# Graph aggregation, linear attention and top-1 mixture-of-experts layer

A Trainium2 kernel in raw Bass, and a series of changes to it. Each change is traced through the code, then its result is given.

The kernel normalises 49 tiles of 128 nodes, sums neighbour rows per tile by one-hot matmuls into `pA`, adds a linear-attention result, and routes each node to one of eight experts. Each engine has its own program, and semaphores with running counts order the programs. `step(t)` handles aggregation, routing and expert work, while the attention of 49 query tiles is spread over the first 13 steps as `tick(i)`, with `TICK0[t]` as the first tick of step `t`. In a tick, PE computes the divisor into `pT` and the next query into `pQ`, ACT copies the divisor to `dn` and applies the feature functions, and DVE forms `qf` in `queries`, `qn` in `shares` and the output in `result`. `pT` is also where PE turns the aggregated sums that ACT's `columns(t)` copies out.

## The inputs

The reference program's inputs, by name, type and shape:

~~~text
x: float32 [6250, 256]
src: int32 [100000]
dst: int32 [100000]
L0_gnn_W: float32 [256, 256]
L0_gnn_b: float32 [256]
L0_mix_wq: float32 [256, 256]
L0_mix_bq: float32 [256]
L0_mix_wk: float32 [256, 256]
L0_mix_bk: float32 [256]
L0_mix_wv: float32 [256, 256]
L0_mix_bv: float32 [256]
L0_mix_wo: float32 [256, 256]
L0_mix_bo: float32 [256]
L0_ffn_gate_w: float32 [256, 8]
L0_ffn_gate_b: float32 [8]
L0_ffn_w1: float32 [8, 256, 1024]
L0_ffn_b1: float32 [8, 1024]
L0_ffn_w2: float32 [8, 1024, 256]
L0_ffn_b2: float32 [8, 256]
~~~

## The kernel

This version passes the check below. Parts that the changes do not touch are left out, as marked.

~~~python
from contextlib import ExitStack
import concourse.bass as bass
from concourse import mybir
F32 = mybir.dt.float32
F16 = mybir.dt.float16
I32 = mybir.dt.int32
ALU = mybir.AluOpType
ACT = mybir.ActivationFunctionType
AX = mybir.AxisListType.X
P = 128
D = 256
DK = D // P
DX = D + 1
DC = D - 1
HEADS = 8
HD = D // HEADS
HB = P // HD
N = 6250
NT = -(-N // P)
LAST = N - (NT - 1) * P
E = 100000
EC = -(-E // P)
G = 4
RQ = 7
FIRST = 4
RING = RQ * G
TRIPS = 2
BODY = TRIPS * RQ
IDX = BODY * G
HALF = IDX // 2
EQ = -(-EC // (G * BODY)) * BODY
TURNS = EQ // BODY
ECP = EQ * G
PACK = 256
EBLK = -(-ECP // P)
OQ = 4
EARLY = 4
NB = 4
BATCHES = -(-NT // NB)
ESTG = 1024
NX = 8
F = 1024
FC = F // P
CAP = 977
SLOTS = 1024
JOBS = SLOTS // P
ES = 16
ROWS = NX * ES * P
LO = 2048.0
ROW = D + 4
C_RSTD, C_NMR, C_PRB, C_TOK = D, D + 1, D + 2, D + 3
RB = 6
RING_X = -(-(RQ - FIRST) * G * D // DX) - 1
LAG = RQ - 2
KB = 4
HALF_B = NB // 2
TICKS = [t for t in range(RING_X, NT) if t % 3]
BEHIND = 2
T0 = 8
LEAD = 3
END = NT + BEHIND
J0 = END - T0
PLANNED = J0 + LEAD
JB = 4
TICKS_OF = (8, 7, 5, 5, 4, 4, 4, 3, 2, 2, 2, 2, 2)
TICK0 = [sum(TICKS_OF[:t]) for t in range(len(TICKS_OF) + 1)]
ATT = len(TICKS_OF)
assert TICK0[-1] == NT + 1 and ATT > T0 + 1
FB = 4
PB = 8
GW = D + NX
BIG = 1.0e6
EPS = 1e-5
PAD_DST = 100000.0
MAGIC = 1.5 * 2.0 ** 23
def gps_block(nc, x, src, dst, gnn_w, gnn_b, wq, bq, wk, bk, wv, bv, wo, bo,
              gate_w, gate_b, w1, b1, w2, b2, out):
    table = nc.dram_tensor("table", [NT * P, 2 * D], F16).ap()
    rows = nc.dram_tensor("rows", [ROWS, ROW], F32).ap()
# ... lines 80 to 83 left out
    with ExitStack() as ctx:
        def sb(name, shape, dt=F32):
            return ctx.enter_context(nc.sbuf_tensor(name, shape, dt))
        def bank(name):
            return ctx.enter_context(nc.psum_tensor(name, [P, 512], F32))
        def sem(name):
            return ctx.enter_context(nc.semaphore(name))
# ... lines 91 to 94 left out
        def upper_of(n):
            upper[0] += n
            assert upper[0] <= NX * FC * D
            return w2s[:, upper[0] - n:upper[0]]
# ... lines 99 to 120 left out
        def part_of(n):
            at[0] += n
            assert at[0] <= x0 + NT * DX, at[0] - x0 - NT * DX
            return shared[:, at[0] - n:at[0]]
# ... lines 125 to 223 left out
        S = {n: sem(n) for n in names}
# ... lines 225 to 228 left out
            def __init__(self, eng, s, at=0):
                self.eng, self.s, self.n, self.at = eng, s, 0, at
            def __call__(self, ins):
                ins.then_inc(self.s, 1)
                self.n += 1
                self.eng.wait_ge(self.s, self.at + self.n)
            def mark(self, ins):
                ins.then_inc(self.s, 1)
                self.n += 1
            def wait(self):
                self.eng.wait_ge(self.s, self.at + self.n)
        def hold(eng, name):
            eng.sem_inc(S[name], 1)
        def batch_tiles(i):
            return range(i * NB, min(i * NB + NB, NT))
        def edge_f(a):
            return edges[:, a * ESTG:a * ESTG + EBLK * P].rearrange("p (b e) -> p b e", e=P)
        def turned(t):
            return (pD, pA)[t % 2][:, 0:D]
        def keys_ps(t):
            return (pT, pQ, pX, pY)[t % KB][:, 0:GW]
        def normed(eng, t):
            i, j = t // NB, t % NB
            if j < HALF_B:
                eng.wait_ge(S["ln_xn"], i * HALF_B + j + 1)
            else:
                eng.wait_ge(S["ln_xv"], i * HALF_B + j - HALF_B + 1)
        def load_plan(eng, j, k):
            tile = eng.value_load(planw[0:1, bass.ds(j % PB, 1)], min_val=0, max_val=(NX - 1) * ES + JOBS)
            return tile if k == 0 else eng.snap(tile // ES)
        @block.sync
        def _(sp):
            def load_x(i):
                t0, n = i * NB, len(batch_tiles(i))
                if n == NB:
                    sp.dma_start(xall[:, t0:t0 + NB, 0:D], x_t[t0:t0 + NB, :, :].rearrange("t p d -> p t d")).then_inc(x_in[i], 16)
                else:
                    sp.wait_ge(S["x_pad"], 1)
                    sp.dma_start(xall[0:LAST, t0, 0:D], x[(NT - 1) * P:N, :]).then_inc(x_in[i], 16)
# ... lines 268 to 303 left out
            def load_res(i, last=False):
                sp.wait_ge(S["xo_ok"], i)
                hold(sp, "sp_hold")
                if last:
                    sp.dma_start(xres[0:LAST, :], x[(NT - 1) * P:N, :]).then_inc(S["xr_in"], 16)
                else:
                    sp.dma_start(xres, x_t[bass.ds(i, 1), :, :].rearrange("t p d -> p (t d)")).then_inc(S["xr_in"], 16)
# ... lines 311 to 325 left out
            def stored(t):
                sp.wait_ge(S["row_st"], t * 16 + 16)
                sp.sem_inc(S["row_stored"], 1)
# ... lines 329 to 348 left out
            def load_bias(j, first=False):
                e = load_plan(sp, j, 1)
                if not first:
                    sp.wait_ge(S["y_sb"], j)
                    hold(sp, "sp_hold")
                sp.dma_start(b2r, b2[bass.ds(e, 1), :].broadcast_to([P, D])).then_inc(S["b2_in"], 16)
            def load_out(e):
                sp.dma_start(w2s[:, bass.ds(e * FC * D, FC * D)].rearrange("p (c d) -> p c d", c=FC),
                             w2[bass.ds(e, 1), :, :].rearrange("e (c p) d -> p (e c) d", p=P)).then_inc(S["w_big"], 16)
            def step(t, rows=True, weights=True, bias=True, big=False):
                if not isinstance(t, int) or 1 <= t <= NT:
                    store_x1(t - 1, isinstance(t, int) and t == NT)
# ... lines 361 to 397 left out
        def _(g):
            g.memset(edges[:, 0:ESTG].bitcast(I32), int(PAD_DST)).then_inc(S["e_padded"], 1)
            g.memset(edges[:, ESTG:2 * ESTG].bitcast(I32), 0).then_inc(S["e_padded"], 1)
            g.memset(xall[:, NT - 1, 0:D], 0.0).then_inc(S["x_pad"], 1)
# ... lines 402 to 406 left out
            g.memset(zero16, 0.0).then_inc(S["consts"], 1)
            g.memset(eps[:, 0:1], EPS).then_inc(S["consts"], 1)
            g.iota(tok_i[:, :], [[P, NT]], base=0, channel_multiplier=1).then_inc(S["consts"], 1)
            g.memset(eps[:, 1:2], 1e-6).then_inc(S["consts"], 1)
            g.memset(xall[:, :, D:DX], 1.0).then_inc(S["consts"], 1)
            g.memset(tall[:, :, DC:D], 1.0).then_inc(S["consts"], 1)
# ... lines 413 to 443 left out
                def send(b):
                    g.indirect_dma_start(out[:, :], bass.IndirectOffsetOnAxis(ap=jtok[:, b:b + 1], axis=0),
                                         fin[:, b, :], None,
                                         bounds_check=N - 1, oob_is_err=False).then_inc(S["fin_sc"], 16)
# ... lines 448 to 453 left out
                def send(b):
                    g.indirect_dma_start(rows[:, :], bass.IndirectOffsetOnAxis(ap=row_at[:, b:b + 1], axis=0), rows_sb[:, b, :], None,
                                         bounds_check=ROWS - 1, oob_is_err=False).then_inc(S["scat_done"], 16)
# ... lines 457 to 461 left out
            def load_end(reg, t):
                g.load(reg, words[0:1, bass.ds(t, 1)])
                w = g.snap(reg)
                g.reg_mov(reg, w // PACK + w % PACK)
                g.reg_add(reg, reg, -1)
            def events(tile, tend, done_r, f):
                with g.While(lambda: g.snap(tend) < f - LAG):
                    event(g.snap(tile), done_r)
                    g.reg_add(tile, tile, 1)
                    load_end(tend, g.snap(tile) + BEHIND)
                g.sem_inc(S["pool_hold"], 1)
            def report(s, count):
                g.wait_ge(landed[s], count)
                g.sem_inc(S["relayed"], 1)
            def copy_idx(i, half):
                o = half * HALF
                g.tensor_copy(idx[:, o:o + HALF], src_t[:, bass.ds((i % TURNS) * IDX + o, HALF)]).then_inc(S["idx_ok"], 1)
# ... lines 479 to 521 left out
        def _(a):
# ... lines 523 to 527 left out
            a.dma_start(gws[:, :, :], gate_w.rearrange("(k p) n -> p k n", p=P)).then_inc(S["w_in"], 16)
            with nc.allow_non_contiguous_dma(reason="bias columns"):
                a.dma_start(gbias[:, :], bo.rearrange("(k p) -> p k", p=P)).then_inc(S["w_in"], 16)
            a.wait_ge(S["consts"], 10)
            def std_(i):
                t0, n = i * NB, len(batch_tiles(i))
                a.wait_ge(S["ln_stats"], i + 1)
                a.activation(std[:, t0:t0 + n], mv[:, t0:t0 + n, 1], ACT.Sqrt, bias=eps[:, 0:1]).then_inc(S["ln_std"], 1)
            def columns_out(t):
                a.wait_ge(S["xt_ps"], t + 1)
                a.activation(xts[:, t, :, :].rearrange("p k n -> p (k n)"), turned(t), ACT.Copy).then_inc(S["xt_sb"], 1)
            def high(t):
                normed(a, t)
                a.activation(tall[:, t, 0:DC], xall[:, t, 0:DC], ACT.Copy).then_inc(S["ln_hi"], 1)
            def low(t):
                a.wait_ge(S["ln_dif"], t + 1)
                a.activation(tall[:, t, D:D + DC], dif[:, t % NB, 0:DC], ACT.Copy, scale=LO).then_inc(S["ln_lo"], 1)
            std_(0)
            std_(1)
            for t in range(NT + 2):
                if t < NT:
                    high(t)
                    if t % NB == NB - 1 and t // NB + 2 < BATCHES:
                        std_(t // NB + 2)
                if 1 <= t < NT + 1:
# ... lines 553 to 559 left out
            def features(t, b):
                a.wait_ge(S["kb_ok"], t + 1)
                a.activation(kr[:, b, :], kb[:, b, :], ACT.Relu)
                a.activation(kb[:, b, :], kb[:, b, :], ACT.Exp).then_inc(S["ke_ok"], 1)
            a.wait_ge(S["kv_used"], KB)
            for t in range(NT):
                if t >= KB:
                    a.wait_ge(S["kv_used"], t + 1)
                features(t, t % KB)
            a.wait_ge(S["kv_used"], NT + KB)
            for k in range(DK):
                ins = a.activation(gs[:, k, :], (pH0, pH1)[k][:, 0:DX], ACT.Copy)
            ins.then_inc(S["gs_ok"], 1)
            a.wait_ge(S["gt_ps"], 1)
            a.activation(gt[:, :, :].rearrange("p k n -> p (k n)"), pY[:, :], ACT.Copy)
            a.activation(ksr[0:1, :], pX[0:1, 0:D], ACT.Copy).then_inc(S["gt_ok"], 1)
            a.wait_ge(S["m_ps"], 1)
            for k in range(DK):
                a.activation(ms[:, k, :], (pQ, pT)[k][:, 0:GW], ACT.Copy).then_inc(S["ms_ok"], 1)
            def ready(t):
                a.wait_ge(S["agg_done"], t + 1)
                a.sem_inc(S["act_hold"], 1)
                if not isinstance(t, int) or t > 0:
                    a.wait_ge(S["rdeg_ok"], t)
                    a.sem_inc(S["act_hold"], 1)
                a.activation(ss, pA[:, :], ACT.Copy).then_inc(S["ah_ok"], 1)
            def query(i):
                a.wait_ge(S["q_ps"], i + 1)
                a.sem_inc(S["act_hold"], 1)
                for out_, f in ((qr, ACT.Relu), (qe, ACT.Exp)):
                    for k in range(DK):
                        ins = a.activation(out_[:, k * P:(k + 1) * P], pQ[:, k * P:(k + 1) * P], f, bias=bqs[:, k:k + 1])
                ins.then_inc(S["qe_ok"], 1)
            def tick(i):
                a.wait_ge(S["d_ps"], i + 1)
                a.sem_inc(S["act_hold"], 1)
                a.activation(dn, pT[:, 0:D], ACT.Identity, bias=eps[:, 1:2]).then_inc(S["dn_ok"], 1)
                if not isinstance(i, int) or i + 1 < NT:
                    query(i + 1)
            def ticks_of(t):
                lo, hi = TICK0[t], min(TICK0[t + 1], NT - 1)
                if lo < hi:
                    with a.Fori(lo, hi) as i:
                        tick(i)
                if lo <= NT - 1 < TICK0[t + 1]:
                    tick(NT - 1)
            def deviation(t):
                a.wait_ge(S["st_ok"], t + 1)
                a.activation(sd[:, 0:1], sc[:, 1:2], ACT.Sqrt, bias=eps[:, 0:1]).then_inc(S["sd_ok"], 1)
            def softmax(t):
                a.wait_ge(S["nmx_ok"], t + 1)
                a.activation(rows_sb[:, t % RB, C_TOK:C_TOK + 1].bitcast(I32), tok_i[:, bass.ds(t, 1)], ACT.Copy)
                a.activation(lg[:, 1, :], lg[:, 0, :], ACT.Exp, bias=sc[:, 4:5], scale=-1.0, accum_out=sc[:, 5:6]).then_inc(S["ex_ok"], 1)
            def job_rows(j):
                a.wait_ge(S["j_in"], j * 16 + 16)
                a.sem_inc(S["act_hold"], 1)
                a.activation(xj, jrow[:, j % JB, 0:D], ACT.Identity,
                             scale=jrow[:, j % JB, C_RSTD:C_RSTD + 1],
                             bias=jrow[:, j % JB, C_NMR:C_NMR + 1]).then_inc(S["xj_ok"], 1)
            def job_bias(j):
                a.wait_ge(S["b2_in"], j * 16 + 16)
                a.sem_inc(S["act_hold"], 1)
                a.activation(b2r, b2r, ACT.Copy, scale=jrow[:, j % JB, C_PRB:C_PRB + 1]).then_inc(S["b2_ok"], 1)
            def columns(t, node, job):
                a.wait_ge(S["t_ps"], t + 1)
                lo, hi = 0 if node else D, 2 * D if job else D
                a.activation(cols[:, lo:hi], pT[:, lo:hi], ACT.Copy).then_inc(S["t_sb"], 1)
            def hidden(j):
                e = load_plan(a, j, 1)
                for h, (name, ph) in enumerate((("h0_ps", pH0), ("h1_ps", pH1))):
                    a.wait_ge(S[name], j + 1)
                    for c in range(FC // 2):
                        ins = a.activation(hs[:, h * FC // 2 + c, :], ph[:, c * P:(c + 1) * P], ACT.Relu,
                                           bias=b1s[:, bass.ds(e * FC + h * FC // 2 + c, 1)])
                    ins.then_inc(S["h_sb"], 1)
            def step(t, turn=True, work=True, out_=True):
                inner = not isinstance(t, int)
                if inner or t < NT:
                    ready(t)
                if turn:
                    job_rows(t - T0 + 1)
                if inner or 1 <= t <= NT:
                    deviation(t - 1)
                if out_:
                    job_bias(t - T0 - 1)
                if work:
                    hidden(t - T0)
                columns(t, inner or t < NT, turn)
                if inner or 1 <= t <= NT:
                    softmax(t - 1)
                if not inner and t < ATT:
                    ticks_of(t)
            query(0)
# ... lines 653 to 655 left out
            step(T0, True, True, False)
            for t in range(T0 + 1, ATT):
                step(t)
            with a.Fori(ATT, NT - 1) as t:
                step(t)
            for t in range(NT - 1, END):
# ... lines 662 to 674 left out
        def _(pe):
            pe.wait_ge(S["ident_ok"], 2)
            def turn_edges(a):
                pe.wait_ge(S["e_f32"], a + 1)
                for b in range(EBLK):
                    o = ((pT, pQ), (pX, pY))[a][b // 4][:, (b % 4) * P:(b % 4 + 1) * P]
                    ins = pe.transpose(o, edge_f(a)[:, b, :], ident[:, :])
                ins.then_inc(S["e_ps"], 1)
# ... lines 683 to 720 left out
            for a in range(2):
                ins = pe.matmul(pT[0:1, a * 64:a * 64 + NT], lohi[:, a:a + 1], ident[0:NT, 0:NT], start=True, stop=True)
            ins.then_inc(S["e_rowps"], 1)
            pe.wait_ge(S["e_row"], 1)
            pe.matmul(pX[0:NT, 0:1], new_row[0:1, 0:NT], ident[0:1, 0:1], start=True, stop=True).then_inc(S["e_newps"], 1)
            pe.wait_ge(S["e_new"], 1)
            pe.matmul(pT[0:1, 0:NT], new_col[:, :], tri[0:NT, 0:NT], start=True, stop=True).then_inc(S["e_baseps"], 1)
            gp = (pH0, pH1)
            pe.wait_ge(S["xt_sb"], NT)
# ... lines 730 to 734 left out
            def project(t):
                if t >= KB:
                    pe.wait_ge(S["kb_ok"], t - KB + 1)
                for k in range(DK):
                    ins = pe.matmul(keys_ps(t), xts[:, t, k, :], wks[:, k, :], start=(k == 0), stop=(k == DK - 1))
                ins.then_inc(S["k_ps"], 1)
            def sum_keys(t, b, rows_n=P, last=False):
                pe.wait_ge(S["kk_ok"], t + 1)
                for k in range(DK):
                    ins = pe.matmul(gp[k][:, 0:DX], kr[0:rows_n, b, k * P:(k + 1) * P], xall[0:rows_n, t, :], start=False, stop=last)
                ins.then_inc(S["kv_used"], 1)
# ... lines 746 to 748 left out
            with pe.register("held") as at_r, pe.register("pair") as pair_r, pe.register("now") as now_r, pe.register("last") as last_r:
                pe.reg_mov(at_r, 0)
                pe.reg_mov(pair_r, 1)
                def load_span(t):
                    return pe.value_load(words[0:1, bass.ds(t, 1)], min_val=1, max_val=EQ * NT * PACK)
                def add(f, final):
# ... lines 755 to 758 left out
                    for j in range(G):
                        m = pe.matmul(pA[:, :], onehot[:, n % OQ, j, :], gathered[:, (f % RQ) * G + j, :], start=False,
                                      stop=final and j == G - 1)
                        if j == 0:
                            m.then_inc(S["oh_slots"], 1)
# ... lines 764 to 773 left out
                            pe.wait_ge(S["relayed"], f + 1)
                            pe.sem_inc(S["slots"], 1)
                        pe.sem_inc(S["pe_hold"], 1)
                    pe.matmul(pA[:, :], zero16, any16, start=True, stop=False)
                def sum_some():
                    now, last = pe.snap(now_r), pe.snap(last_r)
                    with pe.If(now < last):
                        add(now, False)
                        pe.reg_add(now_r, now_r, 1)
                        pe.sem_inc(S["pe_hold"], 1)
                def sum_rest():
                    now, last = pe.snap(now_r), pe.snap(last_r)
                    with pe.If(now < last):
                        with pe.Fori(now, last) as f:
                            add(f, False)
                        pe.sem_inc(S["pe_hold"], 1)
                    add(last, True)
                    pe.reg_mov(at_r, last)
                def query(i):
                    for m in range(DK):
                        for k in range(DK):
                            ins = pe.matmul(pQ[:, m * P:(m + 1) * P], wqs[:, k, m * P:(m + 1) * P],
                                            xts[:, bass.ds(i, 1), k, :].rearrange("p t n -> p (t n)"),
                                            start=(k == 0), stop=(k == DK - 1))
                    ins.then_inc(S["q_ps"], 1)
                def divisor():
                    for m in range(DK):
                        ins = pe.matmul(pT[:, m * P:(m + 1) * P], ks[:, m, :], qf[:, m * P:(m + 1) * P], start=True, stop=True)
                    ins.then_inc(S["d_ps"], 1)
                def attend():
                    for m in range(DK):
                        pe.matmul(pD[:, 0:GW], qn[:, m * P:(m + 1) * P], ms[:, m, :], start=(m == 0), stop=False)
                    pe.matmul(pD[:, 0:D], tri[0:1, :], bob[0:1, :], start=False, stop=True).then_inc(S["o_ps"], 1)
                def tick(i):
                    inner = not isinstance(i, int)
                    if inner or i < NT:
                        pe.wait_ge(S["qf_ok"], i + 1)
                        pe.sem_inc(S["pe_hold"], 1)
                        divisor()
                    if inner or i + 1 < NT:
                        query(i + 1)
                    if inner or i >= 2:
                        pe.wait_ge(S["xo_ok"], i - 1)
                        pe.sem_inc(S["pe_hold"], 1)
                    if not inner and i == NT:
                        pe.wait_ge(S["qn_ok"], NT)
                    if inner or i >= 1:
                        attend()
                    sum_some()
                def ticks_of(t):
                    pe.wait_ge(S["t_sb"], t + 1)
                    for i in range(TICK0[t], min(TICK0[t + 1], 2)):
                        tick(i)
                    lo, hi = max(TICK0[t], 2), min(TICK0[t + 1], NT - 1)
                    if lo < hi:
                        with pe.Fori(lo, hi) as i:
                            tick(i)
                    for i in range(max(TICK0[t], NT - 1), TICK0[t + 1]):
                        tick(i)
                def project_sum(t):
                    pe.wait_ge(S["t_sb"], t + 1)
                    pe.sem_inc(S["pe_hold"], 1)
                    if not isinstance(t, int) or t >= 1:
                        pe.wait_ge(S["px_free"], t)
                    for k in range(DK):
                        ins = pe.matmul(pX[:, 0:GW], st[:, k * P:(k + 1) * P], wgs[:, k, :], start=(k == 0), stop=(k == DK - 1))
                    return ins
                def count(t):
                    pe.wait_ge(S["oh_ok"], t + 1)
                    if isinstance(t, int) and t == NT - 1:
                        pe.wait_ge(S["px_free"], NT)
                    for c, m in ((GW, tri16), (GW + NX, ones16)):
                        pe.matmul(pX[:, c:c + NX], m, oh16[:, :], start=True, stop=False)
                        ins = pe.matmul(pX[:, c:c + NX], ones16, cnt16[:, :], start=False, stop=True)
                    return ins
                def expert(j):
                    e = load_plan(pe, j, 1)
                    if not isinstance(j, int) or j >= 1:
                        pe.wait_ge(S["y_sb"], j)
                        pe.sem_inc(S["pe_hold"], 1)
                    for c in range(FC):
                        if c % (FC // 2) == 0:
                            pe.wait_ge(S["h_sb"], j * 2 + (1 if c == 0 else 2))
                            pe.sem_inc(S["pe_hold"], 1)
                        ins = pe.matmul(pY[:, 0:D], hs[:, c, :], w2s[:, bass.ds(e * FC * D + c * D, D)], start=(c == 0), stop=(c == FC - 1))
                    ins.then_inc(S["y_ps"], 1)
                def hidden(j):
                    for h in range(2):
                        pe.wait_ge(S["w1b_in" if h else "w1a_in"], j * 16 + 16)
                        for c in range(FC // 2):
                            for k in range(DK):
                                ins = pe.matmul((pH0, pH1)[h][:, c * P:(c + 1) * P], w1b[:, h, k, c * P:(c + 1) * P],
                                                xjt[:, k * P:(k + 1) * P], start=(k == 0), stop=(k == DK - 1))
                        ins.then_inc(S["h1_ps" if h else "h0_ps"], 1)
                def turn_sums(t):
                    pe.wait_ge(S["ah_ok"], t + 1)
                    pe.sem_inc(S["pe_hold"], 1)
                    if isinstance(t, int) and 1 <= t <= ATT:
                        pe.wait_ge(S["dn_ok"], min(TICK0[t], NT))
                    for k in range(DK):
                        pe.matmul(pT[:, k * P:(k + 1) * P], ss[:, k * P:(k + 1) * P], ident[:, :], start=True, stop=False)
                        ins = pe.matmul(pT[:, k * P:(k + 1) * P], ss[:, D + k * P:D + (k + 1) * P], ident_lo[:, :], start=False, stop=True)
                    return ins
                def turn_rows(j):
                    pe.wait_ge(S["xj_ok"], j + 1)
                    pe.sem_inc(S["pe_hold"], 1)
                    for k in range(DK):
                        ins = pe.transpose(pT[:, D + k * P:D + (k + 1) * P], xj[:, k * P:(k + 1) * P], ident[:, :])
                    return ins
                def step(t, turn=True, work=True, out_=True):
                    inner = not isinstance(t, int)
                    if inner or 1 <= t <= NT:
                        ins = project_sum(t - 1)
                    else:
                        pe.wait_ge(S["t_sb"], t)
                    if inner or 2 <= t:
                        ins = count(t - 2)
                    if inner or t >= 1:
                        ins.then_inc(S["px_ps"], 1)
                    if out_:
                        expert(t - T0 - 1)
                    if work:
                        hidden(t - T0)
# ... lines 897 to 901 left out
                    if inner or t + 1 < NT:
                        sum_start(load_span(t + 1))
                        if not inner and t < ATT:
                            ticks_of(t)
                        sum_rest()
# ... lines 907 to 928 left out
                for k in range(DK):
                    if k == 0:
                        pe.wait_ge(S["w_more"], 16 * 5)
                    pe.matmul(pT[:, k * P:(k + 1) * P], bvs[0:1, k * P:(k + 1) * P], ksr[0:1, k * P:(k + 1) * P], start=True, stop=False)
                    for i in range(DK):
                        ins = pe.matmul(pT[:, k * P:(k + 1) * P], wvs[:, i, k * P:(k + 1) * P], gt[:, i, k * P:(k + 1) * P],
                                        start=False, stop=(i == DK - 1))
                ins.then_inc(S["kvt_ps"], 1)
                sum_some()
                pe.wait_ge(S["kvt_ok"], 1)
                for k in range(DK):
                    ins = pe.matmul((pQ, pT)[k][:, 0:GW], kvt[:, k, :], wos[:, k, :], start=True, stop=True)
                ins.then_inc(S["m_ps"], 1)
                sum_some()
# ... lines 943 to 950 left out
                pe.wait_ge(S["w_big"], 16 * NX)
                for t in range(T0 + 1, ATT):
                    step(t)
                with pe.Fori(ATT, NT - 1) as t:
                    step(t)
                for t in range(NT - 1, END):
# ... lines 957 to 959 left out
                with pe.Fori(0, n - 1) as i:
                    j = i + J0
                    expert(j - 1)
                    pe.wait_ge(S["t_sb"], i + END)
                    pe.sem_inc(S["pe_hold"], 1)
                    hidden(j)
                    turn_rows(j + 1).then_inc(S["t_ps"], 1)
                end = pe.value_load(last_job, min_val=J0, max_val=J0 + NX * JOBS)
                expert(n + (J0 - 2))
                pe.wait_ge(S["t_sb"], end + (END - J0))
                pe.sem_inc(S["pe_hold"], 1)
                hidden(end)
                expert(end)
        @block.vector
        def _(v):
# ... lines 975 to 984 left out
            def edge_values(a):
                v.wait_ge(S[("e_dst", "e_src")[a]], 48)
                v.tensor_copy(edge_f(a).rearrange("p b e -> p (b e)"), edge_f(a).bitcast(I32).rearrange("p b e -> p (b e)")).then_inc(S["e_f32"], 1)
            def edge_limits():
                v.wait_ge(S["e_f32"], 2)
                c.mark(v.tensor_reduce(cmin[:, :], edge_f(0), AX, ALU.min))
                c(v.tensor_reduce(cmax[:, :], edge_f(0), AX, ALU.max))
                c.mark(v.tensor_scalar(first_row[0:1, :], iota_row[0:1, 0:NX], float(ES * P), float(P), ALU.mult, ALU.add))
                c.mark(v.tensor_scalar(next_tile_[0:1, :], iota_row[0:1, 0:NX], float(ES), 1.0, ALU.mult, ALU.add))
            def edge_columns(a):
                v.wait_ge(S["e_ps"], a + 1)
                t = (dst_t, src_t)[a]
                b0, b1_ = ((pT, pQ), (pX, pY))[a]
                v.tensor_copy(t[:, 0:512], b0[:, :])
                v.tensor_copy(t[:, 512:ECP], b1_[:, 0:ECP - 512]).then_inc(S["e_copied"], 1)
            def moments(i):
                for j, t in enumerate(batch_tiles(i)):
                    ins = v.bn_aggr(mv[:, t, :], stats[:, i % 2, j, :])
                ins.then_inc(S["ln_stats"], 1)
            def rest(t):
                if t >= NB:
                    v.wait_ge(S["ln_lo"], t - NB + 1)
                v.wait_ge(S["ln_hi"], t + 1)
                v.tensor_tensor(dif[:, t % NB, 0:DC], xall[:, t, 0:DC], tall[:, t, 0:DC], ALU.subtract).then_inc(S["ln_dif"], 1)
# ... lines 1009 to 1016 left out
            def last_row():
                v.wait_ge(S["w_in"], 16 * 7)
                c.mark(v.tensor_tensor(wgs[:, 0, 0:D], wgs[:, 0, 0:D], w_last, ALU.subtract))
                c(v.tensor_tensor(wgs[0:P - 1, 1, 0:D], wgs[0:P - 1, 1, 0:D], w_last[0:P - 1, :], ALU.subtract))
                v.sem_inc(S["wg_ok"], 1)
            def gate_sums():
                v.wait_ge(S["gc_ps"], 1)
                c.mark(v.tensor_copy(wgs[:, :, D:GW], pH0[:, 0:DK * NX].rearrange("p (k n) -> p k n", k=DK)))
                c.mark(v.tensor_copy(wos[:, :, D:GW], pH0[:, DK * NX:2 * DK * NX].rearrange("p (k n) -> p k n", k=DK)))
                c(v.tensor_copy(gcon[:, :, :], pH0[:, 4 * NX:6 * NX].rearrange("p (w n) -> p w n", w=2)))
                v.sem_inc(S["gc_ok"], 1)
# ... lines 1028 to 1074 left out
            def wide(ap):
                return ap.rearrange("p (a b) -> p a b", a=1).broadcast_to([P, NT, EBLK])
# ... lines 1077 to 1088 left out
            v.wait_ge(S["e_bt"], 1)
            c.mark(v.tensor_reduce(lohi[:, 0:1], pX[0:NT, 0:P], AX, ALU.min))
            c(v.tensor_reduce(lohi[:, 1:2], pX[0:NT, P:2 * P], AX, ALU.max))
            c(v.tensor_scalar(lohi[:, 0:1], lohi[:, 0:1], BIG, float(EC - 1), ALU.add, ALU.min))
            c(v.tensor_scalar(new_col[:, :], lohi[:, 0:1], 1.0, None, ALU.add))
            c(v.tensor_tensor(lohi[:, 1:2], lohi[:, 1:2], new_col[:, :], ALU.max))
# ... lines 1095 to 1099 left out
            v.wait_ge(S["e_rowps"], 1)
            c(v.tensor_copy(lh_row[0:1, :, 0:NT], pT[0:1, 0:2 * 64].rearrange("p (a t) -> p a t", a=2)[:, :, 0:NT]))
            c(v.scalar_tensor_tensor(new_row[0:1, 1:NT], lh_row[0:1, 1, 0:NT - 1], -1.0, lh_row[0:1, 0, 1:NT], ALU.add, ALU.is_gt))
            v.sem_inc(S["e_row"], 1)
# ... lines 1104 to 1106 left out
            v.wait_ge(S["e_baseps"], 1)
            c(v.tensor_scalar(base_row[0:1, 0:NT], pT[0:1, 0:NT], float(EQ), None, ALU.mult))
            c.mark(v.tensor_tensor(new_row[0:1, 0:NT], lh_row[0:1, 1, 0:NT], lh_row[0:1, 0, 0:NT], ALU.subtract))
            c(v.tensor_tensor(lh_row[0:1, 0, 0:NT], lh_row[0:1, 0, 0:NT], base_row[0:1, 0:NT], ALU.add))
            c.mark(v.scalar_tensor_tensor(words[0:1, 0:NT], lh_row[0:1, 0, 0:NT], float(PACK), new_row[0:1, 0:NT], ALU.mult, ALU.add))
            c.mark(v.tensor_copy(ends[0:1, 0, :], lh_row[0:1, 0, 0:NT]))
            c.mark(v.tensor_tensor(ends[0:1, 2, :], lh_row[0:1, 0, 0:NT], new_row[0:1, 0:NT], ALU.add))
            c.mark(v.scalar_tensor_tensor(ends[0:1, 1, :], new_row[0:1, 0:NT], float(EARLY), lh_row[0:1, 0, 0:NT], ALU.min, ALU.add))
            c(v.tensor_scalar(rounds, base_row[0:1, NT - 1:NT], 1.0 / BODY, float(TURNS), ALU.mult, ALU.add))
            v.sem_inc(S["spans_ok"], 1)
            c.mark(v.tensor_copy(tile_iota[:, :], iota_row[:, :]))
            c(v.tensor_scalar(gcon[:, 0, :], gcon[:, 0, :], -1.0, None, ALU.mult))
            def keys(t, b):
                v.wait_ge(S["k_ps"], t + 1)
                c.mark(v.scalar_tensor_tensor(xgs[:, t, :], keys_ps(t)[:, D:GW], std[:, t:t + 1], xgs[:, t, :], ALU.mult, ALU.add))
                v.tensor_tensor(kb[:, b, :], keys_ps(t)[:, 0:D], bks, ALU.add).then_inc(S["kb_ok"], 1)
            def features(t, b):
                v.wait_ge(S["ke_ok"], t + 1)
                v.scalar_tensor_tensor(kr[:, b, :], kb[:, b, :], 1.0, kr[:, b, :], ALU.min, ALU.add).then_inc(S["kk_ok"], 1)
            K = {"agg_c": 2, "share_c": 1, "out_c": 1, "x1_c": 2, "route_c": 6, "place_c": 6, "tile_c": 1, "plan_c": 5, "post_c": 4}
            def part(name, t):
                return Chain(v, S[name], t * K[name])
            with v.register("pair_v") as pair_r, v.register("first") as first_r, v.register("early_end") as mid_r, v.register("end") as end_r:
# ... lines 1130 to 1139 left out
                def one_hots(lo, hi, wait=True):
                    with v.Fori(lo, hi) as ch:
                        one_hot(ch, wait)
                def load_ends(t):
                    v.load((first_r, mid_r, end_r), ends[0:1, :, bass.ds(t, 1)])
                def early():
                    one_hots(v.snap(first_r), v.snap(mid_r), wait=False)
                def some():
                    mid, end = v.snap(mid_r), v.snap(end_r)
                    with v.If(mid < end):
                        one_hot(mid)
                        v.reg_add(mid_r, mid_r, 1)
                        v.sem_inc(S["dve_hold"], 1)
                def late():
                    mid, end = v.snap(mid_r), v.snap(end_r)
                    with v.If(mid < end):
                        one_hots(mid, end)
                        v.sem_inc(S["dve_hold"], 1)
                def next_tile(t):
                    load_ends(t + 1)
                    v.wait_ge(S["agg_done"], t + 1)
                    v.sem_inc(S["dve_hold"], 1)
                    v.wait_ge(S["oh_ready"], v.snap(pair_r))
                    v.sem_inc(S["dve_hold"], 1)
                    p = part("tile_c", t)
                    p(v.tensor_scalar(tile_iota[:, :], tile_iota[:, :], float(P), None, ALU.add))
                    early()
                def queries(i):
                    if not isinstance(i, int) or i >= 1:
                        v.wait_ge(S["qn_ok"], i)
                        hold(v, "dve_hold")
                    v.wait_ge(S["qe_ok"], i + 1)
                    v.scalar_tensor_tensor(qf, qe, 1.0, qr, ALU.min, ALU.add).then_inc(S["qf_ok"], 1)
                def shares(i):
                    k = part("share_c", i)
                    v.wait_ge(S["qf_ok"], i + 1)
                    hold(v, "dve_hold")
                    v.wait_ge(S["dn_ok"], i + 1)
                    hold(v, "dve_hold")
                    k(v.reciprocal(dn, dn))
                    assert k.n == K["share_c"]
                    if not isinstance(i, int) or i >= 1:
                        hold(v, "dve_hold")
                        v.wait_ge(S["o_ps"], i)
                        hold(v, "dve_hold")
                    v.tensor_tensor(qn, qf, dn, ALU.mult).then_inc(S["qn_ok"], 1)
                def result(i):
                    k = part("out_c", i)
                    v.wait_ge(S["o_ps"], i + 1)
                    hold(v, "dve_hold")
                    v.wait_ge(S["xr_in"], i * 16 + 16)
                    hold(v, "dve_hold")
                    k.mark(v.tensor_tensor(xgs[:, i, :], pD[:, D:GW], xgs[:, i, :], ALU.add))
                    assert k.n == K["out_c"]
                    v.tensor_tensor(base[:, i, :], pD[:, 0:D], xres, ALU.add).then_inc(S["xo_ok"], 1)
                def tick(i):
                    inner = not isinstance(i, int)
                    if inner or i < NT:
                        shares(i)
                    if inner or i + 1 < NT:
                        queries(i + 1)
                    if inner or i >= 1:
                        result(i - 1)
                def ticks_of(t):
                    for i in range(TICK0[t], max(TICK0[t], 1) + (t > 0)):
                        tick(i)
                    lo, hi = max(TICK0[t], 1) + (t > 0), min(TICK0[t + 1], NT - 1)
                    if lo < hi:
                        with v.Fori(lo, hi) as i:
                            tick(i)
                            some()
                    for i in range(max(lo, NT - 1), TICK0[t + 1]):
                        tick(i)
                        some()
                def degrees(t):
                    k = part("agg_c", t)
                    v.wait_ge(S["ah_ok"], t + 1)
                    hold(v, "dve_hold")
                    k.mark(v.tensor_scalar(deg[:, 0:1], ss[:, DC:D], 1.0, None, ALU.max))
                    k(v.tensor_scalar(deg[:, 1:2], ss[:, DC:D], 1.0, -1.0, ALU.max, ALU.mult))
                    assert k.n == K["agg_c"]
                    v.reciprocal(rdeg[:, :], deg[:, :]).then_inc(S["rdeg_ok"], 1)
                def node_out(t):
                    k = part("x1_c", t)
                    v.wait_ge(S["rdeg_ok"], t + 1)
                    hold(v, "dve_hold")
                    v.wait_ge(S["xo_ok"], t + 1)
                    hold(v, "dve_hold")
                    v.wait_ge(S["row_stored"], t + 1)
                    hold(v, "dve_hold")
                    v.wait_ge(S["row_free"], t + 1)
                    hold(v, "dve_hold")
                    v.wait_ge(S["px_ps"], t + 1)
                    hold(v, "dve_hold")
                    v.scalar_tensor_tensor(rows_sb[:, t % RB, 0:D], pX[:, 0:D], rdeg[:, 0:1], base[:, t, :], ALU.mult, ALU.add).then_inc(S["x1_ok"], 1)
                    k.mark(v.scalar_tensor_tensor(lg[:, 4, :], pX[:, D:GW], rdeg[:, 1:2], xgs[:, t, :], ALU.mult, ALU.subtract))
                    v.wait_ge(S["x1_ok"], t + 1)
                    hold(v, "dve_hold")
                    k(v.bn_stats(stats[:, 0, 0, :], rows_sb[:, t % RB, 0:D]))
                    assert k.n == K["x1_c"]
                    hold(v, "dve_hold")
                    v.bn_aggr(sc[:, 0:2], stats[:, 0, 0, :]).then_inc(S["st_ok"], 1)
                def route(t):
                    k = part("route_c", t)
                    v.wait_ge(S["sd_ok"], t + 1)
                    hold(v, "dve_hold")
                    r_std, r_nmr = (rows_sb[:, t % RB, a:a + 1] for a in (C_RSTD, C_NMR))
                    k(v.reciprocal(r_std, sd[:, 0:1]))
                    k(v.scalar_tensor_tensor(r_nmr, sc[:, 0:1], -1.0, r_std, ALU.mult, ALU.mult))
                    k(v.scalar_tensor_tensor(lg[:, 2, :], gcon[:, 0, :], r_nmr, gbs[:, :], ALU.mult, ALU.add))
                    k(v.scalar_tensor_tensor(lg[:, 0, :], lg[:, 4, :], r_std, lg[:, 2, :], ALU.mult, ALU.add))
                    v.tensor_reduce(sc[:, 4:5], lg[:, 0, :], AX, ALU.min).then_inc(S["nmx_ok"], 1)
                    v.wait_ge(S["nmx_ok"], t + 1)
                    hold(v, "dve_hold")
                    k(v.scalar_tensor_tensor(lg[:, 2, :], lg[:, 0, :], sc[:, 4:5], expert_m8[:, :], ALU.is_le, ALU.mult))
                    k(v.tensor_reduce(sc[:, 6:7], lg[:, 2, :], AX, ALU.min))
                    v.tensor_scalar(oh16[:, :], expert_m8[:, :], sc[:, 6:7], None, ALU.is_equal).then_inc(S["oh_ok"], 1)
                    assert k.n == K["route_c"]
                def place(t):
                    k = part("place_c", t)
                    v.wait_ge(S["oh_ok"], t + 1)
                    hold(v, "dve_hold")
                    v.wait_ge(S["ex_ok"], t + 1)
                    hold(v, "dve_hold")
                    k.mark(v.reciprocal(rows_sb[:, t % RB, C_PRB:C_PRB + 1], sc[:, 5:6]))
                    v.wait_ge(S["px_ps"], t + 2)
                    hold(v, "dve_hold")
                    k(v.tensor_tensor(lg[:, 3, :], pX[:, GW:GW + NX], oh16[:, :], ALU.mult))
                    k.mark(v.tensor_reduce(sc[:, 7:8], lg[:, 3, :], AX, ALU.add))
# ... lines 1269 to 1395 left out
_INS = ["x", "src", "dst", "L0_gnn_W", "L0_gnn_b", "L0_mix_wq", "L0_mix_bq", "L0_mix_wk", "L0_mix_bk", "L0_mix_wv", "L0_mix_bv",
        "L0_mix_wo", "L0_mix_bo", "L0_ffn_gate_w", "L0_ffn_gate_b", "L0_ffn_w1", "L0_ffn_b1", "L0_ffn_w2", "L0_ffn_b2"]
_OUTS = [((N, D), "float32")]
def kernel(**inputs):
# ... lines 1400 to 1405 left out
    for name in _INS:
        a = _np.ascontiguousarray(inputs[name])
        arrays[f"in_{name}_dram"] = a
        args.append(nc.dram_tensor(f"in_{name}_dram", a.shape, _mybir.dt.from_np(a.dtype), kind="ExternalInput").ap())
    for i, (shape, dtype) in enumerate(_OUTS):
        dt = _mybir.dt.from_np(_np.dtype(dtype))
        args.append(nc.dram_tensor(f"out_{i}_dram", shape, dt, kind="ExternalOutput").ap())
# ... lines 1413 to 1417 left out
~~~

## The check

Each version is built for the chip and then run in the instruction-level simulator with its race detector on. The run must end, and the outputs must be finite and agree with the reference within bounds. A version can fail by a data race (a PSUM bank conflict among them), a semaphore race, a deadlock, NaN or inf, wrong values, a read of memory that it has not written, or a refusal by the build. The simulator fills memory that was never written with NaN and refuses most reads of bytes that still belong to an earlier tile.

## Change 1, to the kernel above

~~~diff
--- before.py
+++ after.py
@@ -584,16 +584,16 @@
                     a.sem_inc(S["act_hold"], 1)
                 a.activation(ss, pA[:, :], ACT.Copy).then_inc(S["ah_ok"], 1)
             def query(i):
-                a.wait_ge(S["q_ps"], i + 1)
-                a.sem_inc(S["act_hold"], 1)
-                for out_, f in ((qr, ACT.Relu), (qe, ACT.Exp)):
-                    for k in range(DK):
+                for k in range(DK):
+                    a.wait_ge(S["q_ps"], i * DK + k + 1)
+                    a.sem_inc(S["act_hold"], 1)
+                    for out_, f in ((qr, ACT.Relu), (qe, ACT.Exp)):
                         ins = a.activation(out_[:, k * P:(k + 1) * P], pQ[:, k * P:(k + 1) * P], f, bias=bqs[:, k:k + 1])
                 ins.then_inc(S["qe_ok"], 1)
             def tick(i):
                 a.wait_ge(S["d_ps"], i + 1)
                 a.sem_inc(S["act_hold"], 1)
-                a.activation(dn, pT[:, 0:D], ACT.Identity, bias=eps[:, 1:2]).then_inc(S["dn_ok"], 1)
+                a.activation(dn, pQ[:, D:2 * D], ACT.Identity, bias=eps[:, 1:2]).then_inc(S["dn_ok"], 1)
                 if not isinstance(i, int) or i + 1 < NT:
                     query(i + 1)
             def ticks_of(t):
@@ -795,10 +795,10 @@
                             ins = pe.matmul(pQ[:, m * P:(m + 1) * P], wqs[:, k, m * P:(m + 1) * P],
                                             xts[:, bass.ds(i, 1), k, :].rearrange("p t n -> p (t n)"),
                                             start=(k == 0), stop=(k == DK - 1))
-                    ins.then_inc(S["q_ps"], 1)
+                        ins.then_inc(S["q_ps"], 1)
                 def divisor():
                     for m in range(DK):
-                        ins = pe.matmul(pT[:, m * P:(m + 1) * P], ks[:, m, :], qf[:, m * P:(m + 1) * P], start=True, stop=True)
+                        ins = pe.matmul(pQ[:, D + m * P:D + (m + 1) * P], ks[:, m, :], qf[:, m * P:(m + 1) * P], start=True, stop=True)
                     ins.then_inc(S["d_ps"], 1)
                 def attend():
                     for m in range(DK):
@@ -816,12 +816,11 @@
                         pe.wait_ge(S["xo_ok"], i - 1)
                         pe.sem_inc(S["pe_hold"], 1)
                     if not inner and i == NT:
-                        pe.wait_ge(S["qn_ok"], NT)
+                        pe.wait_ge(S["qn_ok"], 1)
                     if inner or i >= 1:
                         attend()
                     sum_some()
                 def ticks_of(t):
-                    pe.wait_ge(S["t_sb"], t + 1)
                     for i in range(TICK0[t], min(TICK0[t + 1], 2)):
                         tick(i)
                     lo, hi = max(TICK0[t], 2), min(TICK0[t + 1], NT - 1)
@@ -868,8 +867,6 @@
                 def turn_sums(t):
                     pe.wait_ge(S["ah_ok"], t + 1)
                     pe.sem_inc(S["pe_hold"], 1)
-                    if isinstance(t, int) and 1 <= t <= ATT:
-                        pe.wait_ge(S["dn_ok"], min(TICK0[t], NT))
                     for k in range(DK):
                         pe.matmul(pT[:, k * P:(k + 1) * P], ss[:, k * P:(k + 1) * P], ident[:, :], start=True, stop=False)
                         ins = pe.matmul(pT[:, k * P:(k + 1) * P], ss[:, D + k * P:D + (k + 1) * P], ident_lo[:, :], start=False, stop=True)
@@ -1165,9 +1162,6 @@
                     p(v.tensor_scalar(tile_iota[:, :], tile_iota[:, :], float(P), None, ALU.add))
                     early()
                 def queries(i):
-                    if not isinstance(i, int) or i >= 1:
-                        v.wait_ge(S["qn_ok"], i)
-                        hold(v, "dve_hold")
                     v.wait_ge(S["qe_ok"], i + 1)
                     v.scalar_tensor_tensor(qf, qe, 1.0, qr, ALU.min, ALU.add).then_inc(S["qf_ok"], 1)
                 def shares(i):
@@ -1182,7 +1176,9 @@
                         hold(v, "dve_hold")
                         v.wait_ge(S["o_ps"], i)
                         hold(v, "dve_hold")
-                    v.tensor_tensor(qn, qf, dn, ALU.mult).then_inc(S["qn_ok"], 1)
+                    ins = v.tensor_tensor(qn, qf, dn, ALU.mult)
+                    if isinstance(i, int) and i == NT - 1:
+                        ins.then_inc(S["qn_ok"], 1)
                 def result(i):
                     k = part("out_c", i)
                     v.wait_ge(S["o_ps"], i + 1)
~~~

The change moves the divisor from `pT` to `pQ[:, D:2*D]`, signals `q_ps` per half, increments `qn_ok` only in `shares(NT - 1)`, and drops waits on `t_sb`, `dn_ok` and `qn_ok`. Two things are to be checked: whether PE's matmuls into `pQ` stay clear of every part ACT is still reading, and whether `attend` reads `qn` only after `shares` has written it.

`bank` gives every PSUM tensor the shape `[P, 512]` in F32, 2048 bytes per partition, so all of `pQ` is one bank. PE's `query` now raises `q_ps` after each `m`: the count is 1 when columns 0 to 127 are done, and the two matmuls of `m = 1` follow with no wait. ACT's `query(0)` waits for 0 * 2 + 0 + 1 = 1 and then reads `pQ[:, 0:P]` for `ACT.Relu`. Nothing orders this read against PE's write of columns 128 to 255. The Trainium skill's page "PSUM — Partial Sum Buffer" says that two engines in one bank and quadrant collide even at disjoint columns.

Two more faults follow. PE goes from `divisor()` to `query(i + 1)` while ACT reads `pQ[:, D:2 * D]`, and `queries` rewrites `qf` without waiting for the multiply. ACT calls `query(0)` before any tick, so the half-wise read is met first.

For `attend`, `qf_ok` counts `queries(i)`, which DVE issues after `shares(i - 1)`, and the last tick has its own `qn_ok`. The outcome is decided earlier, in `pQ`.

Verdict: it fails with a data race.

Result: the version failed with a data race.

~~~text
PsumBankConflict: PSUM bank conflict (core 0): Activation READ(pQ) and the earlier PE WRITE(pQ) both use PSUM bank 3, partitions 0-31, and nothing orders them: the earlier instruction is PE instruction #467 and engine Activation is only synchronized with PE instructions through #465. Two engines may not access one 2048-byte PSUM bank within the same 32-partition quadrant at the same time, reads included and whether or not their bytes overlap (here partitions 0-127 on PE and 0-127 on Activation): the bank is one single-ported RAM per partition and the hardware does not arbitrate. On trn2 the NEFF runs to completion and NRT reports TRAINIUM_NC_ERROR_TYPE_PSUM_COLLISION (NRT_EXEC_COMPLETED_WITH_ERR, code 1004), a colliding read can return corrupted data and a colliding Activation or DVE write is mostly dropped; measured for every pairing of a PE write, an Activation read or write and a DVE read or write in one block, clean across quadrants and across banks. Order the two with a semaphore wait, or put them on different banks. (neuron-cc's scheduler fences such pairs, in a pass concourse does not run; Tile serializes the accesses to each PSUM bank.)
[cut]
~~~

## Change 2, to the kernel above

~~~diff
--- before.py
+++ after.py
@@ -816,7 +816,7 @@
                         pe.wait_ge(S["xo_ok"], i - 1)
                         pe.sem_inc(S["pe_hold"], 1)
                     if not inner and i == NT:
-                        pe.wait_ge(S["qn_ok"], NT)
+                        pe.wait_ge(S["qn_ok"], 1)
                     if inner or i >= 1:
                         attend()
                     sum_some()
@@ -1165,9 +1165,6 @@
                     p(v.tensor_scalar(tile_iota[:, :], tile_iota[:, :], float(P), None, ALU.add))
                     early()
                 def queries(i):
-                    if not isinstance(i, int) or i >= 1:
-                        v.wait_ge(S["qn_ok"], i)
-                        hold(v, "dve_hold")
                     v.wait_ge(S["qe_ok"], i + 1)
                     v.scalar_tensor_tensor(qf, qe, 1.0, qr, ALU.min, ALU.add).then_inc(S["qf_ok"], 1)
                 def shares(i):
@@ -1182,7 +1179,9 @@
                         hold(v, "dve_hold")
                         v.wait_ge(S["o_ps"], i)
                         hold(v, "dve_hold")
-                    v.tensor_tensor(qn, qf, dn, ALU.mult).then_inc(S["qn_ok"], 1)
+                    ins = v.tensor_tensor(qn, qf, dn, ALU.mult)
+                    if isinstance(i, int) and i == NT - 1:
+                        ins.then_inc(S["qn_ok"], 1)
                 def result(i):
                     k = part("out_c", i)
                     v.wait_ge(S["o_ps"], i + 1)
~~~

The change drops the `qn_ok` wait from `queries`, increments `qn_ok` only in `shares(NT - 1)`, and lowers PE's final wait on it to 1. Two things are to be checked: whether the `qf_ok` wait in PE's `tick` orders `attend` behind the `shares` that wrote `qn`, and whether `queries` rewrites `qf` only after `shares` and `divisor` have read it.

PE's `tick(i)` waits for `qf_ok` at i + 1, and that count comes from `queries(i)`. DVE issues `queries(i)` after `shares(i - 1)`, whose multiply writes the `qn` that `attend` reads in this tick. At i = NT, PE waits for `qn_ok` at 1, which `shares(NT - 1)` alone supplies. The counts pair up.

`qf` is one buffer with two readers. `divisor` is finished before `d_ps` rises, and `shares(i)` waits for the resulting `dn_ok`, so PE's read is over. The other reader is `v.tensor_tensor(qn, qf, dn, ALU.mult)` itself. DVE's `tick(0)` issues it and then `queries(1)`, whose only wait is `qe_ok` at 2. ACT raises that in `query(1)`, behind `q_ps` at 2, and neither count depends on the multiply.

So the `scalar_tensor_tensor` may write `qf` while the multiply's read is not known to be complete, which is a data race. The Trainium skill's page "VectorE: DVE Perf Modes" measures stale data for a same-engine read after a write; for this write after a read it is the detector's rule that breaks.

Verdict: it fails with a data race.

Result: the version failed with a data race.

~~~text
RaceCondition: Single-core race (core 0)
WRITE(shared) without proper synchronization with prior op READ(shared) which is DVE instruction #450, but this WRITE is only synchronized with DVE instructions through #449.
Prior Instruction I-16589 : DVE TensorTensor wait:S[share_c]>=1 out=[dt.float32@shared_set+15392:[[16689, 128], [1, 256]]] in=[dt.float32@shared_set+15136:[[16689, 128], [1, 256]], dt.float32@shared_set+16160:[[16689, 128], [1, 256]]] op=AluOpType.mult 
[cut]
~~~

## Change 3, to the kernel above

~~~diff
--- before.py
+++ after.py
@@ -821,7 +821,6 @@
                         attend()
                     sum_some()
                 def ticks_of(t):
-                    pe.wait_ge(S["t_sb"], t + 1)
                     for i in range(TICK0[t], min(TICK0[t + 1], 2)):
                         tick(i)
                     lo, hi = max(TICK0[t], 2), min(TICK0[t + 1], NT - 1)
~~~

The change removes the wait on `t_sb` at the head of PE's `ticks_of`. Two things are to be checked: whether the first `divisor` of a step writes `pT[:, 0:D]` only after `columns(t)` has copied it, and whether `project_sum` still reads `st` behind a sufficient `t_sb` count.

`columns(t)` on ACT waits for `t_ps` at t + 1, copies `pT[:, lo:hi]` with `lo` = 0 for a node step, and raises `t_sb` to t + 1. `divisor` writes `pT[:, 0:D]`, the same columns. In `tick(0)` of step 0, PE's one remaining wait before `divisor()` is `qf_ok` at 1. DVE raises that in `queries(0)` after `qe_ok` at 1, and ACT raises `qe_ok` in `query(0)`, which it issues before step 0 and so before `columns(0)`.

The wait can thus pass while `columns(0)` is still copying. PE's first matmul then writes the bank that ACT is reading, and overwrites sums not yet copied: a conflict with nothing to order it. Later steps have the same gap, since `query(TICK0[t])` is issued in step t - 1.

`project_sum(t)` opens with its own `pe.wait_ge(S["t_sb"], t + 1)`. Step `t` calls it with t - 1, so it asks for `t` increments, the last from `columns(t - 1)`. That place keeps its order; the first one has lost it.

Verdict: it fails with a data race.

Result: the version failed with a data race.

~~~text
PsumBankConflict: PSUM bank conflict (core 0): PE WRITE(pT) and the earlier Activation READ(pT) both use PSUM bank 2, partitions 0-31, and nothing orders them: the earlier instruction is Activation instruction #279 and engine PE is only synchronized with Activation instructions through #278. Two engines may not access one 2048-byte PSUM bank within the same 32-partition quadrant at the same time, reads included and whether or not their bytes overlap (here partitions 0-127 on Activation and 0-127 on PE): the bank is one single-ported RAM per partition and the hardware does not arbitrate. On trn2 the NEFF runs to completion and NRT reports TRAINIUM_NC_ERROR_TYPE_PSUM_COLLISION (NRT_EXEC_COMPLETED_WITH_ERR, code 1004), a colliding read can return corrupted data and a colliding Activation or DVE write is mostly dropped; measured for every pairing of a PE write, an Activation read or write and a DVE read or write in one block, clean across quadrants and across banks. Order the two with a semaphore wait, or put them on different banks. (neuron-cc's scheduler fences such pairs, in a pass concourse does not run; Tile serializes the accesses to each PSUM bank.)
[cut]
~~~

## Change 4, to the kernel above

~~~diff
--- before.py
+++ after.py
@@ -868,8 +868,6 @@
                 def turn_sums(t):
                     pe.wait_ge(S["ah_ok"], t + 1)
                     pe.sem_inc(S["pe_hold"], 1)
-                    if isinstance(t, int) and 1 <= t <= ATT:
-                        pe.wait_ge(S["dn_ok"], min(TICK0[t], NT))
                     for k in range(DK):
                         pe.matmul(pT[:, k * P:(k + 1) * P], ss[:, k * P:(k + 1) * P], ident[:, :], start=True, stop=False)
                         ins = pe.matmul(pT[:, k * P:(k + 1) * P], ss[:, D + k * P:D + (k + 1) * P], ident_lo[:, :], start=False, stop=True)
~~~

The change removes from `turn_sums` the wait on `dn_ok` that PE made at unrolled steps up to `ATT`. Two things are to be checked: whether ACT issues every tick below `TICK0[t]` before `ready(t)`, and whether `ah_ok` at `t + 1` implies that those ticks' `dn` activations have finished reading `pT[:, 0:D]`.

ACT's `step(t)` begins with `ready(t)` and, below `ATT` = 13, ends with `ticks_of(t)`. `TICK0[1]` is 8, so step 0 issues ticks 0 to 7 through `a.Fori(lo, hi)`, and `ready(1)` comes after them. The same holds up to `TICK0[12]` = 48, where tick 48 closes step 12. Every `dn` activation below `TICK0[t]` therefore stands ahead of `ready(t)` in ACT's program.

`ah_ok` reaches t + 1 through an increment attached to `a.activation(ss, pA[:, :], ACT.Copy)`. By the Trainium skill's page "PSUM — Partial Sum Buffer", ScalarE's queue is strict FIFO and an attached increment fires on completion. At steps 1 to 12, the last `dn` activation ahead of `ready(t)` is followed by the four activations of `query`, and then by the 512-column copy to `ss`. When that copy has completed, the 256-column read of `pT[:, 0:D]` ahead of it has streamed through.

`turn_sums` keeps `pe.wait_ge(S["ah_ok"], t + 1)` in front of its first matmul into `pT`. That wait covers the `dn` reads, so the removed one repeated an order that remains.

Verdict: it passes the check.

Result: the version passed the check.

## Change 5, on top of change 4

~~~diff
--- before.py
+++ after.py
@@ -1163,9 +1163,6 @@
                     p(v.tensor_scalar(tile_iota[:, :], tile_iota[:, :], float(P), None, ALU.add))
                     early()
                 def queries(i):
-                    if not isinstance(i, int) or i >= 1:
-                        v.wait_ge(S["qn_ok"], i)
-                        hold(v, "dve_hold")
                     v.wait_ge(S["qe_ok"], i + 1)
                     v.scalar_tensor_tensor(qf, qe, 1.0, qr, ALU.min, ALU.add).then_inc(S["qf_ok"], 1)
                 def shares(i):
~~~

The change removes the wait on `qn_ok`, and the hold after it, from `queries`, while `shares` still increments `qn_ok` at every call. Two things are to be checked: whether the increments of `qn_ok` stay properly ordered up to PE's one wait for `NT`, and whether `qf_ok` alone orders `attend` behind the `shares` that wrote `qn`.

`shares(i)` ends in `v.tensor_tensor(qn, qf, dn, ALU.mult).then_inc(S["qn_ok"], 1)`, one increment for each of i = 0 to 48. PE's wait asks for `NT` = 49, the sum of all of them, so it passes only when every multiply has completed. That count holds.

For `attend` in `tick(i)`, PE waits for `qf_ok` at i + 1, raised by `queries(i)`, which DVE issues behind `shares(i - 1)`. The counts still pair.

What decides is `qf`, a single buffer that the multiply of `shares(i)` reads and `queries(i + 1)` rewrites. DVE's `tick(0)` issues `shares(0)` and then `queries(1)`, whose one wait is now `qe_ok` at 2. PE's `query(1)` brings `q_ps` to 2, and ACT's `query(1)` then brings `qe_ok` to 2; no link in that chain waits for the multiply. In the version it starts from, `qn_ok` at 1 stood here. The write to `qf` now follows the read in issue order only, which is a data race. Reader and writer share one FIFO queue, reader first, so it is the detector's rule that breaks.

Verdict: it fails with a data race.

Result: the version failed with a data race.

~~~text
RaceCondition: Single-core race (core 0)
WRITE(shared) without proper synchronization with prior op READ(shared) which is DVE instruction #450, but this WRITE is only synchronized with DVE instructions through #449.
Prior Instruction I-16577 : DVE TensorTensor wait:S[share_c]>=1 out=[dt.float32@shared_set+15392:[[16689, 128], [1, 256]]] in=[dt.float32@shared_set+15136:[[16689, 128], [1, 256]], dt.float32@shared_set+16160:[[16689, 128], [1, 256]]] op=AluOpType.mult  update:S[qn_ok]++1
[cut]
~~~
